# A change to a kernel

A Trainium2 kernel in raw Bass. Each change is traced through the code before it is run; then its result is given, and at the end why.

## The kernel

This version passes the check below.

~~~python
import concourse.bass as bass
from concourse import mybir
from contextlib import ExitStack
def modulated_linear_then_gru(
    nc: bass.Bass,
    x_cm: bass.AP,
    cond_cm: bass.AP,
    w_mod_cm: bass.AP,
    w_in_cm: bass.AP,
    w_rec_cm: bass.AP,
    w_out_cm: bass.AP,
    gate_bias: bass.AP,
    out_bias: bass.AP,
    out: bass.AP,
):
    fp32 = mybir.dt.float32
    bf16 = mybir.dt.bfloat16
    ALU = mybir.AluOpType
    ACT = mybir.ActivationFunctionType
    P = 128
    KC = x_cm.shape[1]
    C = P * KC
    B = cond_cm.shape[2]
    T = x_cm.shape[2] // B
    BLOCK = 16
    BC = BLOCK * B
    BODY = 2 * BLOCK
    ITERS = T // BODY
    NB = T // BLOCK
    GROUPS = 4
    GC = T * B // GROUPS
    PARTS = 3
    R, Z, G = 0, 1, 2
    EPS = 1e-8
    SCALE = float(C) ** -0.5
    ctx = ExitStack()
    with ctx:
        def sb(name, shape, dt=fp32):
            return ctx.enter_context(nc.sbuf_tensor(name, shape, dt))
        def pb(name):
            return ctx.enter_context(nc.psum_tensor(name, [P, 512], fp32))
        def sem(name):
            return ctx.enter_context(nc.semaphore(name))
        x = sb("x", [P, KC, T * B])
        x1 = sb("x1", [P, KC, (1 + NB + 1) * BC])
        cond = sb("cond", [P, KC, B])
        w_mod = sb("w_mod", [P, KC, C])
        w_in = sb("w_in", [P, 3, KC, C])
        w_rec = sb("w_rec", [P, 3, KC, C])
        w_rest = sb("w_rest", [P, 3, KC, C])
        w_part = [sb(f"w_part{i}", [P, 3, KC, C], bf16) for i in range(PARTS)]
        w_out = sb("w_out", [P, KC, C])
        bq = sb("bq", [P, KC])
        bias = sb("bias", [96, 3, C])
        bias_hi = sb("bias_hi", [96, 3, C], bf16)
        bias_rest = sb("bias_rest", [96, 3, C])
        bias_mid = sb("bias_mid", [96, 3, C], bf16)
        bias_rest2 = sb("bias_rest2", [96, 3, C])
        bias_parts = sb("bias_parts", [96, 3, C], bf16)
        ones = sb("ones", [96, BC], bf16)
        ys = sb("ys", [P, KC, B])
        ys_sq = sb("ys_sq", [P, KC, B])
        w_mod_sq = sb("w_mod_sq", [P, KC, C])
        d_sq = sb("d_sq", [P, KC, B])
        minus_half = sb("minus_half", [P, KC, B])
        d = sb("d", [P, KC, B])
        xs = sb("xs", [P, KC, T, B])
        lin = sb("lin", [P, KC, T, B])
        PART = 3 * B
        hidden = sb("hidden", [P, KC, BODY, PARTS * PART])
        r_hidden = sb("r_hidden", [P, KC, PARTS, B])
        r_gate = sb("r_gate", [P, KC, B])
        z_sum = sb("z_sum", [P, KC, B])
        z_pre = sb("z_pre", [P, KC, B])
        scan_mul = sb("scan_mul", [P, KC, PART])
        result = sb("result", [P, 2, KC, BC])
        hidden_bf = hidden[:, :, :, :].bitcast(bf16)
        r_hidden_bf = r_hidden[:, :, :, :].rearrange("p k g b -> p k (g b)").bitcast(bf16)
        every_chunk = slice(0, KC)
        def h_word(k, slot, part=0):
            return hidden[:, k, slot, PART * part + 2:PART * (part + 1):3]
        def h_parts(k, slot, lo, hi):
            return hidden_bf[:, k, slot, 2 * PART * lo + 5:2 * PART * hi:6]
        def rh_parts(k, lo, hi):
            return r_hidden_bf[:, k, 2 * B * lo + 1:2 * B * hi:2]
        chunk_bank = [[pb(f"chunk_bank{p}{k}") for k in range(KC)] for p in range(2)]
        z_bank = [pb(f"z_bank{p}") for p in range(2)]
        z_rec_bank = pb("z_rec_bank")
        y_bank = pb("y_bank")
        lin_bank = [chunk_bank[1], [z_bank[1], y_bank]]
        def pre(parity, gate, m, lo, hi):
            if gate == Z:
                return z_bank[parity][:, m * BC + lo * B:m * BC + hi * B]
            at = 0 if gate == R else BC
            return chunk_bank[parity][m][:, at + lo * B:at + hi * B]
        ld_cond, ld_wmod, ld_bias, ld_bq = sem("ld_cond"), sem("ld_wmod"), sem("ld_bias"), sem("ld_bq")
        ld_x = [sem(f"ld_x{i}") for i in range(GROUPS)]
        ld_win, ld_wrec, ld_wout = sem("ld_win"), sem("ld_wrec"), sem("ld_wout")
        dve_step = sem("dve_step")
        ys_ready = sem("ys_ready")
        wsq_ready = sem("wsq_ready")
        dsq_ready = sem("dsq_ready")
        d_sq_ready = sem("d_sq_ready")
        exponent_ready = sem("exponent_ready")
        d_ready = sem("d_ready")
        bias_ready = sem("bias_ready")
        part_ready = sem("part_ready")
        rest_ready = sem("rest_ready")
        xs_ready = sem("xs_ready")
        linp_ready = sem("linp_ready")
        lin_ready = sem("lin_ready")
        x1_ready = sem("x1_ready")
        y_ready = sem("y_ready")
        res_ready = sem("res_ready")
        stored = [sem(f"stored{q}") for q in range(2)]
        pre_r = [sem(f"pre_r{k}") for k in range(KC)]
        rec_z = sem("rec_z")
        pre_g = [sem(f"pre_g{k}") for k in range(KC)]
        r_ready = [sem(f"r_ready{k}") for k in range(KC)]
        g_ready = [sem(f"g_ready{k}") for k in range(KC)]
        rh_ready = [sem(f"rh_ready{k}") for k in range(KC)]
        rh_rest = sem("rh_rest")
        rh_rest2 = sem("rh_rest2")
        z_summed = sem("z_summed")
        pre_z = sem("pre_z")
        h_ready = [sem(f"h_ready{k}") for k in range(KC)]
        h_rest = [sem(f"h_rest{k}") for k in range(KC)]
        h_rest2 = sem("h_rest2")
        block = ctx.enter_context(nc.Block())
        @block.sync
        def _(sp):
            sp.dma_start(cond[:, :, :], cond_cm).then_inc(ld_cond, 16)
            for q in range(2):
                sp.sem_inc(stored[q], 16)
            sp.dma_start(x[:, :, 0:GC], x_cm[:, :, 0:GC]).then_inc(ld_x[0], 16)
            sp.dma_start(w_rec[:, :, :, :], w_rec_cm).then_inc(ld_wrec, 16)
            for i in range(1, GROUPS):
                at = slice(i * GC, (i + 1) * GC)
                sp.dma_start(x[:, :, at], x_cm[:, :, at]).then_inc(ld_x[i], 16)
            sp.dma_start(w_out[:, :, :], w_out_cm).then_inc(ld_wout, 16)
            def store(n, parity):
                sp.wait_ge(res_ready, (n + 1) * KC)
                sp.dma_start(out[:, :, bass.ds(n * BC, BC)], result[:, 1 - parity, :, :]
                             ).then_inc(stored[1 - parity], 16)
            with sp.Fori(0, ITERS) as it:
                for p in range(2):
                    store(it * 2 + p, p)
            store(NB, 0)
            sp.wait_ge(stored[0], 16 + 16 * ITERS)
            sp.wait_ge(stored[1], 16 + 16 * (ITERS + 1))
        @block.gpsimd
        def _(pool):
            nc.gpsimd.memset(minus_half[:, :, :], -0.5).then_inc(exponent_ready, 1)
            nc.gpsimd.memset(x1[:, :, 0:BC], 0.0)
            nc.gpsimd.memset(x1[:, :, (1 + NB) * BC:], 0.0).then_inc(x1_ready, 1)
            pool.wait_ge(exponent_ready, 1)
            pool.wait_ge(d_sq_ready, 1)
            nc.gpsimd.tensor_tensor(d[:, :, :], d_sq[:, :, :], minus_half[:, :, :], ALU.pow).then_inc(d_ready, 1)
            for i in range(GROUPS):
                pool.wait_ge(lin_ready, i + 1)
                for k in range(KC):
                    add = nc.gpsimd.tensor_tensor(
                        x1[:, k, BC + i * GC:BC + (i + 1) * GC],
                        lin[:, k, :, :].rearrange("p t b -> p (t b)")[:, i * GC:(i + 1) * GC],
                        x[:, k, i * GC:(i + 1) * GC], ALU.add)
                add.then_inc(x1_ready, 1)
        @block.scalar
        def _(act):
            act.dma_start(w_mod[:, :, :], w_mod_cm).then_inc(ld_wmod, 16)
            act.dma_start(bias[:, :, :], gate_bias).then_inc(ld_bias, 16)
            act.dma_start(w_in[:, :, :, :], w_in_cm).then_inc(ld_win, 16)
            act.dma_start(bq[:, :], out_bias).then_inc(ld_bq, 16)
            act.wait_ge(ld_wrec, 16)
            nc.scalar.activation(w_part[0][:, :, :, :], w_rec[:, :, :, :], ACT.Copy).then_inc(part_ready, 1)
            act.wait_ge(rest_ready, 1)
            nc.scalar.activation(w_part[1][:, :, :, :], w_rest[:, :, :, :], ACT.Copy).then_inc(part_ready, 1)
            with act.Fori(0, ITERS) as it:
                for s in range(BODY):
                    t = it * BODY + s
                    p, j = s // BLOCK, s % BLOCK
                    for k in range(KC):
                        act.wait_ge(pre_r[k], t + 1)
                        nc.scalar.activation(r_gate[:, k, :], pre(p, R, k, j, j + 1),
                                             ACT.Sigmoid).then_inc(r_ready[k], 1)
                    act.wait_ge(pre_z, t + 1)
                    nc.scalar.activation(scan_mul[:, :, 2::3], z_pre[:, :, :], ACT.Sigmoid, scale=-1.0)
                    for k in range(KC):
                        act.wait_ge(pre_g[k], t + 1)
                        nc.scalar.activation(hidden[:, k, (s - 1) % BODY, 3:3 + PART:3], pre(p, G, k, j, j + 1),
                                             ACT.Tanh).then_inc(g_ready[k], 1)
        @block.vector
        def _(dve):
            done = [0]
            def own(ins):
                done[0] += 1
                ins.then_inc(dve_step, 1)
                dve.wait_ge(dve_step, done[0])
            def split_h(slot, t1):
                for k in range(KC):
                    dve.wait_ge(h_ready[k], t1)
                    nc.vector.tensor_tensor(h_word(k, slot, 1), h_word(k, slot), h_parts(k, slot, 0, 1), ALU.subtract
                                            ).then_inc(h_rest[k], 1)
                dve.wait_ge(h_rest[1], t1)
                nc.vector.tensor_tensor(h_word(every_chunk, slot, 2), h_word(every_chunk, slot, 1),
                                        h_parts(every_chunk, slot, 1, 2), ALU.subtract).then_inc(h_rest2, 1)
                nc.vector.tensor_copy(hidden[:, :, slot, 4:4 + PART:3], h_word(every_chunk, slot))
            dve.wait_ge(ld_cond, 16)
            own(nc.vector.tensor_scalar(ys[:, :, :], cond[:, :, :], SCALE, None, ALU.mult))
            nc.vector.tensor_tensor(ys_sq[:, :, :], ys[:, :, :], ys[:, :, :], ALU.mult).then_inc(ys_ready, 1)
            dve.wait_ge(ld_wmod, 16)
            nc.vector.tensor_tensor(w_mod_sq[:, :, :], w_mod[:, :, :], w_mod[:, :, :], ALU.mult).then_inc(wsq_ready, 1)
            def scale_x(i):
                dve.wait_ge(ld_x[i], 16)
                steps = slice(i * T // GROUPS, (i + 1) * T // GROUPS)
                for k in range(KC):
                    mul = nc.vector.tensor_tensor(
                        xs[:, k, steps, :], x[:, k, i * GC:(i + 1) * GC].rearrange("p (t b) -> p t b", b=B),
                        ys[:, k, :].unsqueeze(1).to_broadcast([P, T // GROUPS, B]), ALU.mult)
                mul.then_inc(xs_ready, 1)
            def modulate(i):
                dve.wait_ge(linp_ready, i + 1)
                steps = slice(i * T // GROUPS, (i + 1) * T // GROUPS)
                for k in range(KC):
                    mul = nc.vector.tensor_tensor(
                        lin[:, k, steps, :], lin_bank[i % 2][k][:, :].rearrange("p (t b) -> p t b", b=B),
                        d[:, k, :].unsqueeze(1).to_broadcast([P, T // GROUPS, B]), ALU.mult)
                mul.then_inc(lin_ready, 1)
            scale_x(0)
            own(nc.vector.memset(hidden[:, :, :, :], 0.0))
            for k in range(KC):
                nc.vector.tensor_copy(h_word(k, BODY - 1), cond[:, k, :]).then_inc(h_ready[k], 1)
            dve.wait_ge(dsq_ready, 1)
            nc.vector.tensor_scalar(d_sq[:, :, :], z_rec_bank[:, 0:KC * B].rearrange("p (k b) -> p k b", k=KC),
                                    EPS, None, ALU.add).then_inc(d_sq_ready, 1)
            split_h(BODY - 1, 1)
            own(nc.vector.memset(scan_mul[:, :, :], 0.0))
            own(nc.vector.memset(scan_mul[:, :, 1::3], -1.0))
            own(nc.vector.memset(ones[:, :], 1.0))
            for i in range(1, GROUPS):
                scale_x(i)
                if i == 1:
                    dve.wait_ge(d_ready, 1)
                modulate(i - 1)
                if i == 1:
                    dve.wait_ge(ld_bias, 16)
                    own(nc.vector.tensor_copy(bias_hi[:, :, :], bias[:, :, :]))
                    own(nc.vector.tensor_tensor(bias_rest[:, :, :], bias[:, :, :], bias_hi[:, :, :], ALU.subtract))
                    own(nc.vector.tensor_copy(bias_mid[:, :, :], bias_rest[:, :, :]))
                    own(nc.vector.tensor_tensor(bias_rest2[:, :, :], bias_rest[:, :, :], bias_mid[:, :, :],
                                                ALU.subtract))
                    nc.vector.tensor_copy(bias_parts[0:32, :, :], bias_hi[0:32, :, :])
                    nc.vector.tensor_copy(bias_parts[32:64, :, :], bias_mid[32:64, :, :])
                    nc.vector.tensor_copy(bias_parts[64:96, :, :], bias_rest2[64:96, :, :]).then_inc(bias_ready, 1)
                if i == 2:
                    dve.wait_ge(part_ready, 1)
                    nc.vector.tensor_tensor(w_rest[:, :, :, :], w_rec[:, :, :, :], w_part[0][:, :, :, :],
                                            ALU.subtract).then_inc(rest_ready, 1)
            modulate(GROUPS - 1)
            dve.wait_ge(part_ready, 2)
            nc.vector.tensor_tensor(w_part[2][:, :, :, :], w_rest[:, :, :, :], w_part[1][:, :, :, :],
                                    ALU.subtract).then_inc(rest_ready, 1)
            dve.wait_ge(ld_bq, 16)
            def finish(it, n, parity, k):
                if k == 0:
                    dve.wait_ge(stored[1 - parity], it * 16 + 16)
                nc.vector.scalar_tensor_tensor(
                    out=result[:, 1 - parity, k, :], in0=y_bank[:, k * BC:(k + 1) * BC], scalar=bq[:, k:k + 1],
                    in1=x1[:, k, bass.ds(n * BC, BC)], op0=ALU.add, op1=ALU.add).then_inc(res_ready, 1)
            with dve.Fori(0, ITERS) as it:
                for s in range(BODY):
                    t = it * BODY + s
                    p, j = s // BLOCK, s % BLOCK
                    n = it * 2 + p
                    before = (s - 1) % BODY
                    for k in range(KC):
                        dve.wait_ge(r_ready[k], t + 1)
                        nc.vector.tensor_tensor(r_hidden[:, k, 0, :], r_gate[:, k, :], h_word(k, before),
                                                ALU.mult).then_inc(rh_ready[k], 1)
                    dve.wait_ge(rh_ready[1], t + 1)
                    nc.vector.tensor_tensor(r_hidden[:, :, 1, :], r_hidden[:, :, 0, :],
                                            r_hidden_bf[:, :, 1:2 * B:2], ALU.subtract).then_inc(rh_rest, 1)
                    dve.wait_ge(rec_z, t + 1)
                    nc.vector.tensor_reduce(
                        z_sum[:, :, :],
                        z_rec_bank[:, 0:KC * PARTS * B].rearrange("p (m g b) -> p m b g", m=KC, g=PARTS),
                        axis=mybir.AxisListType.X, op=ALU.add).then_inc(z_summed, 1)
                    dve.wait_ge(rh_rest, t + 1)
                    nc.vector.tensor_tensor(r_hidden[:, :, 2, :], r_hidden[:, :, 1, :],
                                            r_hidden_bf[:, :, 2 * B + 1:4 * B:2], ALU.subtract).then_inc(rh_rest2, 1)
                    dve.wait_ge(z_summed, t + 1)
                    nc.vector.tensor_tensor(
                        z_pre[:, :, :], z_sum[:, :, :],
                        z_bank[p][:, 0:KC * BC].rearrange("p (m c) -> p m c", m=KC)[:, :, j * B:(j + 1) * B],
                        ALU.add).then_inc(pre_z, 1)
                    if j in (8, 9):
                        if j == 8:
                            dve.wait_ge(y_ready, n + 1)
                        finish(it, n, p, j - 8)
                    for k in range(KC):
                        dve.wait_ge(g_ready[k], t + 1)
                        nc.vector.tensor_tensor_scan(hidden[:, k, s, 0:PART], scan_mul[:, k, :],
                                                     hidden[:, k, before, 2:2 + PART], 0.0, ALU.mult, ALU.add
                                                     ).then_inc(h_ready[k], 1)
                    split_h(s, t + 2)
            dve.wait_ge(y_ready, NB + 1)
            for k in range(KC):
                finish(ITERS, NB, 0, k)
        @block.tensor
        def _(pe):
            def product(cols, w, m, moving, first):
                for k in range(KC):
                    mm = nc.tensor.matmul(cols, w[:, k, m * P:(m + 1) * P], moving(k),
                                          start=(first and k == 0), stop=True, skip_group_check=True)
                return mm
            def in_tile(n, parity, gate, m, k):
                first = k == 0 and (gate == R or (gate == Z and m == 0))
                return nc.tensor.matmul(pre(parity, gate, m, 0, BLOCK), w_in[:, gate, k, m * P:(m + 1) * P],
                                        x1[:, k, bass.ds((n + 1) * BC, BC)],
                                        start=first, stop=True, skip_group_check=True)
            def in_bias(parity, gate, m):
                return nc.tensor.matmul(pre(parity, gate, m, 0, BLOCK), bias_parts[:, gate, m * P:(m + 1) * P],
                                        ones[:, :], start=False, stop=True, skip_group_check=True)
            def out_tile(parity, m, k):
                return nc.tensor.matmul(y_bank[:, m * BC:(m + 1) * BC], w_out[:, k, m * P:(m + 1) * P],
                                        h_word(k, slice(parity * BLOCK, (parity + 1) * BLOCK)),
                                        start=(m == 0 and k == 0), stop=True, skip_group_check=True)
            def rec(cols, gate, m, k, wp, moving, first=False):
                return nc.tensor.matmul(cols, w_part[wp][:, gate, k, m * P:(m + 1) * P], moving,
                                        start=first, stop=True, skip_group_check=True)
            pe.wait_ge(ys_ready, 1)
            pe.wait_ge(wsq_ready, 1)
            for m in range(KC):
                mm = product(z_rec_bank[:, m * B:(m + 1) * B], w_mod_sq, m, lambda k: ys_sq[:, k, :], m == 0)
            mm.then_inc(dsq_ready, 1)
            pe.wait_ge(ld_wmod, 16)
            for i in range(GROUPS):
                pe.wait_ge(xs_ready, i + 1)
                if i >= 2:
                    pe.wait_ge(lin_ready, i - 1)
                for m in range(KC):
                    mm = product(lin_bank[i % 2][m][:, :], w_mod, m,
                                 lambda k: xs[:, k, i * T // GROUPS:(i + 1) * T // GROUPS, :]
                                 .rearrange("p t b -> p (t b)"), True)
                mm.then_inc(linp_ready, 1)
                if i == 1:
                    pe.wait_ge(ld_win, 16)
                    pe.wait_ge(bias_ready, 1)
                    pe.wait_ge(x1_ready, 2)
                    for gate in (R, Z, G):
                        for m in range(KC):
                            for k in range(KC):
                                in_tile(0, 0, gate, m, k)
                            in_bias(0, gate, m)
            pe.wait_ge(lin_ready, GROUPS)
            pe.wait_ge(x1_ready, 1 + GROUPS)
            pe.wait_ge(part_ready, 2)
            pe.wait_ge(rest_ready, 2)
            pe.wait_ge(ld_wout, 16)
            OUT_AT = {1: (0, 0), 2: (0, 1), 3: (1, 0), 4: (1, 1)}
            IN_AT = {j: c for j, c in zip((0, 5, 6, 7, 8, 9, 10, 11, 12, 13, 14, 15),
                                          [(g, m, k) for g in (R, Z, G) for m in range(KC) for k in range(KC)])}
            FIRST_PART = ((0, 0), (1, 0), (0, 1), (1, 1))
            with pe.Fori(0, ITERS) as it:
                for s in range(BODY):
                    t = it * BODY + s
                    p, j = s // BLOCK, s % BLOCK
                    n = it * 2 + p
                    before = (s - 1) % BODY
                    for k, m in FIRST_PART:
                        if m == 0:
                            pe.wait_ge(h_ready[k], t + 1)
                        for wp in range(PARTS):
                            rec(pre(p, R, m, j, j + 1), R, m, k, wp, h_parts(k, before, 0, 1))
                    for k in range(KC):
                        pe.wait_ge(h_rest[k], t + 1)
                        for m in range(KC):
                            for wp in range(2):
                                rec(pre(p, R, m, j, j + 1), R, m, k, wp, h_parts(k, before, 1, 2))
                    pe.wait_ge(h_rest2, t + 1)
                    for m in range(KC):
                        for k in range(KC):
                            mm = rec(pre(p, R, m, j, j + 1), R, m, k, 0, h_parts(k, before, 2, 3))
                        mm.then_inc(pre_r[m], 1)
                    for m in range(KC):
                        for k in range(KC):
                            for wp in range(3):
                                mm = rec(z_rec_bank[:, m * PARTS * B:(m + 1) * PARTS * B], Z, m, k, wp,
                                         h_parts(k, before, 0, PARTS), m == 0 and k == 0 and wp == 0)
                    mm.then_inc(rec_z, 1)
                    for k, m in FIRST_PART:
                        if m == 0:
                            pe.wait_ge(rh_ready[k], t + 1)
                        for wp in range(PARTS):
                            rec(pre(p, G, m, j, j + 1), G, m, k, wp, rh_parts(k, 0, 1))
                    pe.wait_ge(rh_rest, t + 1)
                    for m in range(KC):
                        for k in range(KC):
                            for wp in range(2):
                                rec(pre(p, G, m, j, j + 1), G, m, k, wp, rh_parts(k, 1, 2))
                    pe.wait_ge(rh_rest2, t + 1)
                    for m in range(KC):
                        for k in range(KC):
                            mm = rec(pre(p, G, m, j, j + 1), G, m, k, 0, rh_parts(k, 2, 3))
                        mm.then_inc(pre_g[m], 1)
                    if j in OUT_AT:
                        m, k = OUT_AT[j]
                        if m == 0 and k == 0 and p == 1:
                            pe.wait_ge(res_ready, n * KC)
                        mm = out_tile(1 - p, m, k)
                        if m == KC - 1 and k == KC - 1:
                            mm.then_inc(y_ready, 1)
                    if j in IN_AT:
                        gate, m, k = IN_AT[j]
                        in_tile(n + 1, 1 - p, gate, m, k)
                        if k == KC - 1:
                            in_bias(1 - p, gate, m)
            for k in range(KC):
                pe.wait_ge(h_ready[k], T + 1)
            pe.wait_ge(res_ready, KC * NB)
            for m in range(KC):
                for k in range(KC):
                    mm = out_tile(1, m, k)
            mm.then_inc(y_ready, 1)
def kernel(**inputs):
    import numpy as np
    import concourse.bacc as bacc
    from concourse.bass_utils import run_bass_kernel_spmd
    def channel_major(a):
        return np.ascontiguousarray(np.asarray(a).T.reshape(-1, 128, a.shape[0]).transpose(1, 0, 2))
    x = np.asarray(inputs["x"])
    nb, nt, nch = x.shape
    w = {g: (inputs[f"L1_cond_Wx{g}"], inputs[f"L1_cond_Wh{g}"]) for g in "rzh"}
    bias = np.zeros((96, 3, nch), x.dtype)
    for i, g in enumerate("rzh"):
        for row in (0, 32, 64):
            bias[row, i] = inputs[f"L1_cond_bx{g}"]
            bias[row + 1, i] = inputs[f"L1_cond_bh{g}"]
    arrays = {
        "x_cm": channel_major(x.transpose(1, 0, 2).reshape(nt * nb, nch)),
        "cond_cm": channel_major(inputs["cond_1024"]),
        "w_mod_cm": channel_major(np.asarray(inputs["L0_cond_weight"]).T),
        "w_in_cm": np.ascontiguousarray(np.stack([channel_major(w[g][0]) for g in "rzh"], 1)),
        "w_rec_cm": np.ascontiguousarray(np.stack([channel_major(w[g][1]) for g in "rzh"], 1)),
        "w_out_cm": channel_major(inputs["L1_cond_Whq"]),
        "gate_bias": bias,
        "out_bias": np.ascontiguousarray(np.asarray(inputs["L1_cond_bhq"]).reshape(-1, 128).T),
    }
    nc = bacc.Bacc("TRN2", target_bir_lowering=False, num_devices=1)
    args = [nc.dram_tensor(k, a.shape, mybir.dt.from_np(a.dtype), kind="ExternalInput").ap() for k, a in arrays.items()]
    out = nc.dram_tensor("out_cm", (128, nch // 128, (nt + 16) * nb), mybir.dt.from_np(x.dtype), kind="ExternalOutput").ap()
    modulated_linear_then_gru(nc, *args, out)
    got = run_bass_kernel_spmd(nc, [arrays], core_ids=[0]).results[0]["out_cm"]
    return np.ascontiguousarray(got[:, :, 16 * nb:].reshape(128, nch // 128, nt, nb).transpose(3, 2, 1, 0).reshape(nb, nt, nch))
~~~

## The check

Each version is built for the chip and then run in the instruction-level simulator with its race detector on. The run must end, and the outputs must be finite and agree with the reference within bounds. A version can fail by a data race, a semaphore race, a deadlock, NaN or inf, wrong values, a read of memory that it has not written, or a refusal by the build. The simulator fills memory that was never written with NaN and refuses most reads of bytes that still belong to an earlier tile. The race detector takes semaphore waits and drains, with what follows from them, as order. Queue order serves between TensorE's matmuls and transposes, except in the row-tile case below; on another engine it does not order a compute instruction's write after an earlier compute instruction's read, whatever the distance. It also counts as data races, when nothing orders them, two engines on one PSUM bank and 32-partition quadrant, reads included; two matmuls from different row tiles of one tiling mode into one bank and quadrant; and two Pool instructions in which different Q7 cores both read or both write the same 16 partitions, the cores being counted from each operand's start partition. A wait on an engine's compute instruction covers its earlier compute instructions. Most reads of SBUF or PSUM bytes last written under another tensor's name are refused, padding included.

## Change 1, to the kernel above

~~~diff
--- before.py
+++ after.py
@@ -47,17 +47,20 @@
         w_mod = sb("w_mod", [P, KC, C])
         w_in = sb("w_in", [P, 3, KC, C])
         w_rec = sb("w_rec", [P, 3, KC, C])
-        w_rest = sb("w_rest", [P, 3, KC, C])
+        w_rec_rest = sb("w_rec_rest", [P, 3, KC, C])
+        w_rec_rest2 = sb("w_rec_rest2", [P, 3, KC, C])
+        w_in_rest = sb("w_in_rest", [P, 3, KC, C])
+        w_in_rest2 = sb("w_in_rest2", [P, 3, KC, C])
+        w_out_rest = sb("w_out_rest", [P, KC, C])
+        w_out_rest2 = sb("w_out_rest2", [P, KC, C])
+        x1_rest = sb("x1_rest", [P, KC, (1 + NB + 1) * BC])
+        x1_rest2 = sb("x1_rest2", [P, KC, (1 + NB + 1) * BC])
         w_part = [sb(f"w_part{i}", [P, 3, KC, C], bf16) for i in range(PARTS)]
         w_out = sb("w_out", [P, KC, C])
         bq = sb("bq", [P, KC])
-        bias = sb("bias", [96, 3, C])
-        bias_hi = sb("bias_hi", [96, 3, C], bf16)
-        bias_rest = sb("bias_rest", [96, 3, C])
-        bias_mid = sb("bias_mid", [96, 3, C], bf16)
-        bias_rest2 = sb("bias_rest2", [96, 3, C])
-        bias_parts = sb("bias_parts", [96, 3, C], bf16)
-        ones = sb("ones", [96, BC], bf16)
+        gate_bx_bh = sb("gate_bx_bh", [P, 2, 3, KC])
+        bias = sb("bias", [P, 3, KC])
+        z_in = sb("z_in", [P, 2, KC, BLOCK, B])
         ys = sb("ys", [P, KC, B])
         ys_sq = sb("ys_sq", [P, KC, B])
         w_mod_sq = sb("w_mod_sq", [P, KC, C])
@@ -74,6 +77,10 @@
         z_pre = sb("z_pre", [P, KC, B])
         scan_mul = sb("scan_mul", [P, KC, PART])
         result = sb("result", [P, 2, KC, BC])
+        def high(words):
+            return words.bitcast(bf16).rearrange(
+                {2: "p (c two) -> p c two", 3: "p k (c two) -> p k c two",
+                 4: "p g k (c two) -> p g k c two"}[len(words.shape)], two=2)[..., 1]
         hidden_bf = hidden[:, :, :, :].bitcast(bf16)
         r_hidden_bf = r_hidden[:, :, :, :].rearrange("p k g b -> p k (g b)").bitcast(bf16)
         every_chunk = slice(0, KC)
@@ -84,13 +91,13 @@
         def rh_parts(k, lo, hi):
             return r_hidden_bf[:, k, 2 * B * lo + 1:2 * B * hi:2]
         chunk_bank = [[pb(f"chunk_bank{p}{k}") for k in range(KC)] for p in range(2)]
-        z_bank = [pb(f"z_bank{p}") for p in range(2)]
+        z_bank = pb("z_bank")
         z_rec_bank = pb("z_rec_bank")
         y_bank = pb("y_bank")
-        lin_bank = [chunk_bank[1], [z_bank[1], y_bank]]
+        lin_bank = [chunk_bank[1], [z_rec_bank, y_bank]]
         def pre(parity, gate, m, lo, hi):
             if gate == Z:
-                return z_bank[parity][:, m * BC + lo * B:m * BC + hi * B]
+                return z_bank[:, m * BC + lo * B:m * BC + hi * B]
             at = 0 if gate == R else BC
             return chunk_bank[parity][m][:, at + lo * B:at + hi * B]
         ld_cond, ld_wmod, ld_bias, ld_bq = sem("ld_cond"), sem("ld_wmod"), sem("ld_bias"), sem("ld_bq")
@@ -104,8 +111,15 @@
         exponent_ready = sem("exponent_ready")
         d_ready = sem("d_ready")
         bias_ready = sem("bias_ready")
+        in0_ready = sem("in0_ready")
+        hidden_clear = sem("hidden_clear")
         part_ready = sem("part_ready")
         rest_ready = sem("rest_ready")
+        bulk_rest = sem("bulk_rest")
+        bulk_parts = sem("bulk_parts")
+        x1_own = sem("x1_own")
+        x1_parts = sem("x1_parts")
+        z_ready = sem("z_ready")
         xs_ready = sem("xs_ready")
         linp_ready = sem("linp_ready")
         lin_ready = sem("lin_ready")
@@ -132,6 +146,8 @@
             sp.dma_start(cond[:, :, :], cond_cm).then_inc(ld_cond, 16)
             for q in range(2):
                 sp.sem_inc(stored[q], 16)
+            for k in range(KC):
+                sp.sem_inc(g_ready[k], 1)
             sp.dma_start(x[:, :, 0:GC], x_cm[:, :, 0:GC]).then_inc(ld_x[0], 16)
             sp.dma_start(w_rec[:, :, :, :], w_rec_cm).then_inc(ld_wrec, 16)
             for i in range(1, GROUPS):
@@ -152,10 +168,15 @@
         def _(pool):
             nc.gpsimd.memset(minus_half[:, :, :], -0.5).then_inc(exponent_ready, 1)
             nc.gpsimd.memset(x1[:, :, 0:BC], 0.0)
+            nc.gpsimd.memset(hidden[:, :, BLOCK:BODY - 1, 2::3], 0.0).then_inc(hidden_clear, 1)
             nc.gpsimd.memset(x1[:, :, (1 + NB) * BC:], 0.0).then_inc(x1_ready, 1)
             pool.wait_ge(exponent_ready, 1)
             pool.wait_ge(d_sq_ready, 1)
             nc.gpsimd.tensor_tensor(d[:, :, :], d_sq[:, :, :], minus_half[:, :, :], ALU.pow).then_inc(d_ready, 1)
+            def split_weight(w, rest, rest2, nth):
+                nc.gpsimd.tensor_tensor(rest[...], w[...], high(w[...]), ALU.subtract).then_inc(bulk_rest, 1)
+                pool.wait_ge(bulk_rest, nth)
+                nc.gpsimd.tensor_tensor(rest2[...], rest[...], high(rest[...]), ALU.subtract).then_inc(bulk_parts, 1)
             for i in range(GROUPS):
                 pool.wait_ge(lin_ready, i + 1)
                 for k in range(KC):
@@ -164,16 +185,34 @@
                         lin[:, k, :, :].rearrange("p t b -> p (t b)")[:, i * GC:(i + 1) * GC],
                         x[:, k, i * GC:(i + 1) * GC], ALU.add)
                 add.then_inc(x1_ready, 1)
+                if i == 0:
+                    pool.wait_ge(ld_wout, 16)
+                    split_weight(w_out, w_out_rest, w_out_rest2, 1)
+                if i == 1:
+                    pool.wait_ge(ld_win, 16)
+                    split_weight(w_in, w_in_rest, w_in_rest2, 2)
+            pool.wait_ge(x1_ready, 1 + GROUPS)
+            with pool.Fori(0, NB) as n:
+                cols = bass.ds((n + 2) * BC, BC)
+                nc.gpsimd.tensor_tensor(x1_rest[:, :, cols], x1[:, :, cols], high(x1[:, :, :])[:, :, cols],
+                                        ALU.subtract).then_inc(x1_own, 1)
+                pool.wait_ge(x1_own, n + 1)
+                nc.gpsimd.tensor_tensor(x1_rest2[:, :, cols], x1_rest[:, :, cols], high(x1_rest[:, :, :])[:, :, cols],
+                                        ALU.subtract).then_inc(x1_parts, 1)
         @block.scalar
         def _(act):
             act.dma_start(w_mod[:, :, :], w_mod_cm).then_inc(ld_wmod, 16)
-            act.dma_start(bias[:, :, :], gate_bias).then_inc(ld_bias, 16)
+            act.dma_start(gate_bx_bh[:, :, :, :], gate_bias).then_inc(ld_bias, 16)
             act.dma_start(w_in[:, :, :, :], w_in_cm).then_inc(ld_win, 16)
             act.dma_start(bq[:, :], out_bias).then_inc(ld_bq, 16)
             act.wait_ge(ld_wrec, 16)
-            nc.scalar.activation(w_part[0][:, :, :, :], w_rec[:, :, :, :], ACT.Copy).then_inc(part_ready, 1)
+            nc.scalar.activation(w_part[0][:, :, :, :], high(w_rec[:, :, :, :]), ACT.Copy)
             act.wait_ge(rest_ready, 1)
-            nc.scalar.activation(w_part[1][:, :, :, :], w_rest[:, :, :, :], ACT.Copy).then_inc(part_ready, 1)
+            nc.scalar.activation(w_part[1][:, :, :, :], high(w_rec_rest[:, :, :, :]), ACT.Copy)
+            act.wait_ge(rest_ready, 2)
+            nc.scalar.activation(w_part[2][:, :, :, :], high(w_rec_rest2[:, :, :, :]), ACT.Copy
+                                 ).then_inc(part_ready, 1)
+            act.wait_ge(bias_ready, 1)
             with act.Fori(0, ITERS) as it:
                 for s in range(BODY):
                     t = it * BODY + s
@@ -181,13 +220,13 @@
                     for k in range(KC):
                         act.wait_ge(pre_r[k], t + 1)
                         nc.scalar.activation(r_gate[:, k, :], pre(p, R, k, j, j + 1),
-                                             ACT.Sigmoid).then_inc(r_ready[k], 1)
+                                             ACT.Sigmoid, bias=bias[:, R, k:k + 1]).then_inc(r_ready[k], 1)
                     act.wait_ge(pre_z, t + 1)
                     nc.scalar.activation(scan_mul[:, :, 2::3], z_pre[:, :, :], ACT.Sigmoid, scale=-1.0)
                     for k in range(KC):
                         act.wait_ge(pre_g[k], t + 1)
                         nc.scalar.activation(hidden[:, k, (s - 1) % BODY, 3:3 + PART:3], pre(p, G, k, j, j + 1),
-                                             ACT.Tanh).then_inc(g_ready[k], 1)
+                                             ACT.Tanh, bias=bias[:, G, k:k + 1]).then_inc(g_ready[k], 1)
         @block.vector
         def _(dve):
             done = [0]
@@ -226,39 +265,35 @@
                         d[:, k, :].unsqueeze(1).to_broadcast([P, T // GROUPS, B]), ALU.mult)
                 mul.then_inc(lin_ready, 1)
             scale_x(0)
-            own(nc.vector.memset(hidden[:, :, :, :], 0.0))
+            dve.wait_ge(ld_bias, 16)
+            own(nc.vector.tensor_tensor(bias[:, :, :], gate_bx_bh[:, 0, :, :], gate_bx_bh[:, 1, :, :], ALU.add))
+            nc.vector.memset(scan_mul[:, :, 0::3], 0.0)
+            nc.vector.memset(scan_mul[:, :, 1::3], -1.0).then_inc(bias_ready, 1)
             for k in range(KC):
                 nc.vector.tensor_copy(h_word(k, BODY - 1), cond[:, k, :]).then_inc(h_ready[k], 1)
             dve.wait_ge(dsq_ready, 1)
             nc.vector.tensor_scalar(d_sq[:, :, :], z_rec_bank[:, 0:KC * B].rearrange("p (k b) -> p k b", k=KC),
                                     EPS, None, ALU.add).then_inc(d_sq_ready, 1)
             split_h(BODY - 1, 1)
-            own(nc.vector.memset(scan_mul[:, :, :], 0.0))
-            own(nc.vector.memset(scan_mul[:, :, 1::3], -1.0))
-            own(nc.vector.memset(ones[:, :], 1.0))
             for i in range(1, GROUPS):
                 scale_x(i)
                 if i == 1:
                     dve.wait_ge(d_ready, 1)
                 modulate(i - 1)
-                if i == 1:
-                    dve.wait_ge(ld_bias, 16)
-                    own(nc.vector.tensor_copy(bias_hi[:, :, :], bias[:, :, :]))
-                    own(nc.vector.tensor_tensor(bias_rest[:, :, :], bias[:, :, :], bias_hi[:, :, :], ALU.subtract))
-                    own(nc.vector.tensor_copy(bias_mid[:, :, :], bias_rest[:, :, :]))
-                    own(nc.vector.tensor_tensor(bias_rest2[:, :, :], bias_rest[:, :, :], bias_mid[:, :, :],
-                                                ALU.subtract))
-                    nc.vector.tensor_copy(bias_parts[0:32, :, :], bias_hi[0:32, :, :])
-                    nc.vector.tensor_copy(bias_parts[32:64, :, :], bias_mid[32:64, :, :])
-                    nc.vector.tensor_copy(bias_parts[64:96, :, :], bias_rest2[64:96, :, :]).then_inc(bias_ready, 1)
                 if i == 2:
-                    dve.wait_ge(part_ready, 1)
-                    nc.vector.tensor_tensor(w_rest[:, :, :, :], w_rec[:, :, :, :], w_part[0][:, :, :, :],
+                    dve.wait_ge(ld_wrec, 16)
+                    nc.vector.tensor_tensor(w_rec_rest[:, :, :, :], w_rec[:, :, :, :], high(w_rec[:, :, :, :]),
                                             ALU.subtract).then_inc(rest_ready, 1)
             modulate(GROUPS - 1)
-            dve.wait_ge(part_ready, 2)
-            nc.vector.tensor_tensor(w_part[2][:, :, :, :], w_rest[:, :, :, :], w_part[1][:, :, :, :],
+            dve.wait_ge(rest_ready, 1)
+            nc.vector.tensor_tensor(w_rec_rest2[:, :, :, :], w_rec_rest[:, :, :, :], high(w_rec_rest[:, :, :, :]),
                                     ALU.subtract).then_inc(rest_ready, 1)
+            def take_z(parity, m):
+                nc.vector.tensor_scalar(z_in[:, parity, m, :, :].rearrange("p s b -> p (s b)"), z_bank[:, m * BC:(m + 1) * BC],
+                                        bias[:, Z, m:m + 1], None, ALU.add)
+            dve.wait_ge(in0_ready, 1)
+            for m in range(KC):
+                take_z(0, m)
             dve.wait_ge(ld_bq, 16)
             def finish(it, n, parity, k):
                 if k == 0:
@@ -290,14 +325,18 @@
                     dve.wait_ge(z_summed, t + 1)
                     nc.vector.tensor_tensor(
                         z_pre[:, :, :], z_sum[:, :, :],
-                        z_bank[p][:, 0:KC * BC].rearrange("p (m c) -> p m c", m=KC)[:, :, j * B:(j + 1) * B],
+                        z_in[:, p, :, j, :],
                         ALU.add).then_inc(pre_z, 1)
-                    if j in (8, 9):
-                        if j == 8:
+                    if j in (5, 6):
+                        if j == 5:
                             dve.wait_ge(y_ready, n + 1)
-                        finish(it, n, p, j - 8)
+                        finish(it, n, p, j - 5)
+                    if j in (9, 10):
+                        if j == 9:
+                            dve.wait_ge(z_ready, n + 1)
+                        take_z(1 - p, j - 9)
                     for k in range(KC):
-                        dve.wait_ge(g_ready[k], t + 1)
+                        dve.wait_ge(g_ready[k], t + 2)
                         nc.vector.tensor_tensor_scan(hidden[:, k, s, 0:PART], scan_mul[:, k, :],
                                                      hidden[:, k, before, 2:2 + PART], 0.0, ALU.mult, ALU.add
                                                      ).then_inc(h_ready[k], 1)
@@ -317,13 +356,37 @@
                 return nc.tensor.matmul(pre(parity, gate, m, 0, BLOCK), w_in[:, gate, k, m * P:(m + 1) * P],
                                         x1[:, k, bass.ds((n + 1) * BC, BC)],
                                         start=first, stop=True, skip_group_check=True)
-            def in_bias(parity, gate, m):
-                return nc.tensor.matmul(pre(parity, gate, m, 0, BLOCK), bias_parts[:, gate, m * P:(m + 1) * P],
-                                        ones[:, :], start=False, stop=True, skip_group_check=True)
             def out_tile(parity, m, k):
                 return nc.tensor.matmul(y_bank[:, m * BC:(m + 1) * BC], w_out[:, k, m * P:(m + 1) * P],
                                         h_word(k, slice(parity * BLOCK, (parity + 1) * BLOCK)),
                                         start=(m == 0 and k == 0), stop=True, skip_group_check=True)
+            PRODUCTS = ((0, 0), (1, 0), (2, 0), (0, 1), (1, 1), (0, 2))
+            W_IN = [high(w[:, :, :, :]) for w in (w_in, w_in_rest, w_in_rest2)]
+            X1 = [high(x[:, :, :]) for x in (x1, x1_rest, x1_rest2)]
+            W_OUT = [high(w[:, :, :]) for w in (w_out, w_out_rest, w_out_rest2)]
+            BULK = [("out", None, m, k, i) for m in range(KC) for k in range(KC) for i in range(6)] + \
+                [("in", gate, m, k, i) for gate in (Z, R, G) for m in range(KC) for k in range(KC) for i in range(6)]
+            def bulk(at, n, p):
+                what, gate, m, k, i = BULK[at]
+                wp, part = PRODUCTS[i]
+                cols = slice(m * P, (m + 1) * P)
+                first = k == 0 and i == 0
+                last = k == KC - 1 and m == KC - 1 and i == 5
+                if what == "out":
+                    mm = nc.tensor.matmul(y_bank[:, m * BC:(m + 1) * BC], W_OUT[wp][:, k, cols],
+                                          h_parts(k, slice((1 - p) * BLOCK, (2 - p) * BLOCK), part, part + 1),
+                                          start=(first and m == 0), stop=True, skip_group_check=True)
+                    if last:
+                        mm.then_inc(y_ready, 1)
+                else:
+                    if gate == Z and first and m == 0:
+                        pe.wait_ge(x1_parts, n + 1)
+                    mm = nc.tensor.matmul(pre(1 - p, gate, m, 0, BLOCK), W_IN[wp][:, gate, k, cols],
+                                          X1[part][:, k, bass.ds((n + 1 + 1) * BC, BC)],
+                                          start=first and (gate == R or (gate == Z and m == 0)),
+                                          stop=True, skip_group_check=True)
+                    if gate == Z and last:
+                        mm.then_inc(z_ready, 1)
             def rec(cols, gate, m, k, wp, moving, first=False):
                 return nc.tensor.matmul(cols, w_part[wp][:, gate, k, m * P:(m + 1) * P], moving,
                                         start=first, stop=True, skip_group_check=True)
@@ -344,76 +407,59 @@
                 mm.then_inc(linp_ready, 1)
                 if i == 1:
                     pe.wait_ge(ld_win, 16)
-                    pe.wait_ge(bias_ready, 1)
                     pe.wait_ge(x1_ready, 2)
                     for gate in (R, Z, G):
                         for m in range(KC):
                             for k in range(KC):
-                                in_tile(0, 0, gate, m, k)
-                            in_bias(0, gate, m)
+                                mm = in_tile(0, 0, gate, m, k)
+                    mm.then_inc(in0_ready, 1)
             pe.wait_ge(lin_ready, GROUPS)
-            pe.wait_ge(x1_ready, 1 + GROUPS)
-            pe.wait_ge(part_ready, 2)
-            pe.wait_ge(rest_ready, 2)
-            pe.wait_ge(ld_wout, 16)
-            OUT_AT = {1: (0, 0), 2: (0, 1), 3: (1, 0), 4: (1, 1)}
-            IN_AT = {j: c for j, c in zip((0, 5, 6, 7, 8, 9, 10, 11, 12, 13, 14, 15),
-                                          [(g, m, k) for g in (R, Z, G) for m in range(KC) for k in range(KC)])}
-            FIRST_PART = ((0, 0), (1, 0), (0, 1), (1, 1))
+            pe.wait_ge(part_ready, 1)
+            pe.wait_ge(bulk_parts, 2)
+            pe.wait_ge(hidden_clear, 1)
+            FIRST_PART = ((0, 0), (0, 1), (1, 0), (1, 1))
             with pe.Fori(0, ITERS) as it:
                 for s in range(BODY):
                     t = it * BODY + s
                     p, j = s // BLOCK, s % BLOCK
                     n = it * 2 + p
                     before = (s - 1) % BODY
-                    for k, m in FIRST_PART:
-                        if m == 0:
-                            pe.wait_ge(h_ready[k], t + 1)
-                        for wp in range(PARTS):
-                            rec(pre(p, R, m, j, j + 1), R, m, k, wp, h_parts(k, before, 0, 1))
-                    for k in range(KC):
-                        pe.wait_ge(h_rest[k], t + 1)
-                        for m in range(KC):
+                    def gate_products(gate, parts, done, ready, bank1_read, rest, rest2):
+                        for k, m in FIRST_PART:
+                            if m == 0:
+                                pe.wait_ge(ready[k], t + 1)
+                            elif k == 0:
+                                pe.wait_ge(bank1_read, t + 1)
+                            for wp in range(PARTS):
+                                rec(pre(p, gate, m, j, j + 1), gate, m, k, wp, parts(k, 0, 1))
+                        def second(m, k):
                             for wp in range(2):
-                                rec(pre(p, R, m, j, j + 1), R, m, k, wp, h_parts(k, before, 1, 2))
-                    pe.wait_ge(h_rest2, t + 1)
-                    for m in range(KC):
+                                rec(pre(p, gate, m, j, j + 1), gate, m, k, wp, parts(k, 1, 2))
+                        def third(m):
+                            for k in range(KC):
+                                mm = rec(pre(p, gate, m, j, j + 1), gate, m, k, 0, parts(k, 2, 3))
+                            mm.then_inc(done[m], 1)
                         for k in range(KC):
-                            mm = rec(pre(p, R, m, j, j + 1), R, m, k, 0, h_parts(k, before, 2, 3))
-                        mm.then_inc(pre_r[m], 1)
+                            if k < len(rest):
+                                pe.wait_ge(rest[k], t + 1)
+                            second(0, k)
+                        second(1, 0)
+                        pe.wait_ge(rest2, t + 1)
+                        third(0)
+                        second(1, 1)
+                        third(1)
+                    gate_products(R, lambda k, lo, hi: h_parts(k, before, lo, hi), pre_r, h_ready, g_ready[1],
+                                  h_rest, h_rest2)
                     for m in range(KC):
                         for k in range(KC):
                             for wp in range(3):
                                 mm = rec(z_rec_bank[:, m * PARTS * B:(m + 1) * PARTS * B], Z, m, k, wp,
                                          h_parts(k, before, 0, PARTS), m == 0 and k == 0 and wp == 0)
                     mm.then_inc(rec_z, 1)
-                    for k, m in FIRST_PART:
-                        if m == 0:
-                            pe.wait_ge(rh_ready[k], t + 1)
-                        for wp in range(PARTS):
-                            rec(pre(p, G, m, j, j + 1), G, m, k, wp, rh_parts(k, 0, 1))
-                    pe.wait_ge(rh_rest, t + 1)
-                    for m in range(KC):
-                        for k in range(KC):
-                            for wp in range(2):
-                                rec(pre(p, G, m, j, j + 1), G, m, k, wp, rh_parts(k, 1, 2))
-                    pe.wait_ge(rh_rest2, t + 1)
-                    for m in range(KC):
-                        for k in range(KC):
-                            mm = rec(pre(p, G, m, j, j + 1), G, m, k, 0, rh_parts(k, 2, 3))
-                        mm.then_inc(pre_g[m], 1)
-                    if j in OUT_AT:
-                        m, k = OUT_AT[j]
-                        if m == 0 and k == 0 and p == 1:
-                            pe.wait_ge(res_ready, n * KC)
-                        mm = out_tile(1 - p, m, k)
-                        if m == KC - 1 and k == KC - 1:
-                            mm.then_inc(y_ready, 1)
-                    if j in IN_AT:
-                        gate, m, k = IN_AT[j]
-                        in_tile(n + 1, 1 - p, gate, m, k)
-                        if k == KC - 1:
-                            in_bias(1 - p, gate, m)
+                    bulk(6 * j, n, p)
+                    gate_products(G, rh_parts, pre_g, rh_ready, r_ready[1], [rh_rest], rh_rest2)
+                    for i in range(1, 6):
+                        bulk(6 * j + i, n, p)
             for k in range(KC):
                 pe.wait_ge(h_ready[k], T + 1)
             pe.wait_ge(res_ready, KC * NB)
@@ -430,11 +476,6 @@
     x = np.asarray(inputs["x"])
     nb, nt, nch = x.shape
     w = {g: (inputs[f"L1_cond_Wx{g}"], inputs[f"L1_cond_Wh{g}"]) for g in "rzh"}
-    bias = np.zeros((96, 3, nch), x.dtype)
-    for i, g in enumerate("rzh"):
-        for row in (0, 32, 64):
-            bias[row, i] = inputs[f"L1_cond_bx{g}"]
-            bias[row + 1, i] = inputs[f"L1_cond_bh{g}"]
     arrays = {
         "x_cm": channel_major(x.transpose(1, 0, 2).reshape(nt * nb, nch)),
         "cond_cm": channel_major(inputs["cond_1024"]),
@@ -442,7 +483,8 @@
         "w_in_cm": np.ascontiguousarray(np.stack([channel_major(w[g][0]) for g in "rzh"], 1)),
         "w_rec_cm": np.ascontiguousarray(np.stack([channel_major(w[g][1]) for g in "rzh"], 1)),
         "w_out_cm": channel_major(inputs["L1_cond_Whq"]),
-        "gate_bias": bias,
+        "gate_bias": np.ascontiguousarray(np.stack(
+            [[inputs[f"L1_cond_b{a}{g}"].reshape(-1, 128) for g in "rzh"] for a in "xh"]).transpose(3, 0, 1, 2)),
         "out_bias": np.ascontiguousarray(np.asarray(inputs["L1_cond_bhq"]).reshape(-1, 128).T),
     }
     nc = bacc.Bacc("TRN2", target_bir_lowering=False, num_devices=1)
~~~

### Trace

1. Hunks in order.
 - Allocations: `w_rest` and the 96-partition bias buffers go. `w_*_rest`, `w_*_rest2`, `x1_rest`, `x1_rest2`, `gate_bx_bh`, `bias [P,3,KC]` and `z_in` arrive, with `high()`.
 - Banks: one `z_bank`; `lin_bank[1]` now uses `z_rec_bank` and `y_bank`.
 - Semaphores: `in0_ready`, `hidden_clear`, `bulk_*`, `x1_own`, `x1_parts`, `z_ready`.
 - SP: one increment on each `g_ready`.
 - Pool: clears part of `hidden`, splits weights, splits `x1` in a loop.
 - ACT: weight parts from high halves, and bias operands.
 - DVE: full memset of `hidden` removed, bias sum, `take_z`, `finish` at j=5,6, `g_ready` wait t+2.
 - PE: `bulk` replaces `out_tile`/`in_tile`/`in_bias` in the loop; `gate_products` reordered; several waits gone.
 - Host: bias layout.

2. Shapes. The indices imply KC=2, and `lin_bank` rearranged whole gives T*B=2048. B is not printed. Fixed tensors (x, xs, lin, three x1, weights, w_part) take about 151 KiB. B-dependent ones take about 3.6 KiB per unit of B. B=4 gives about 166 KiB and B=8 about 181 KiB. B=16 would come to about 209 KiB, above the roughly 208 KiB the Trainium skill's SBUF page calls usable. The total cannot be fixed from the printed lines; small B fits.

3. Who writes `hidden` without the full memset? At t=0 the scan reads slot 31, words `2:2+PART`. Words 2,5,.. come from the `cond` copy, words 3,6,..,PART from Tanh, and words 4,7,..,PART+1 from the copy in `split_h`. All are written. `h_parts(k, 31, 0, 3)` reads the high halves of words written by `h_word` parts 0, 1 and 2. `bulk` at n=0 reads slots 16..31. Slots 16..30 are covered by `memset(hidden[:, :, BLOCK:BODY - 1, 2::3]` over all 9B words, and slot 31 by `split_h`. PE waits `hidden_clear` and, before `bulk(0)`, `h_rest2`. The DVE scan into slot 16 comes far behind that PE wait.

4. `scan_mul`: 0::3 and 1::3 by memset, 2::3 by ACT before Tanh. DVE's later waits on its own `rh_ready` cover the memsets. Nothing is left unwritten.

5. Does SP's `sem_inc(g_ready[k], 1)` make a semaphore race? At t=0 PE waits `g_ready[1]` ≥ 1. ACT's first increment needs `pre_g`, which is behind that wait, so only SP's can meet it. DVE waits ≥ 2 at t=0, needing SP's 1 and ACT's 1, since ACT's second needs h of t=1. At t=5 PE's ≥ 6 is SP plus five. `g_ready[0]` has no PE wait, but SP increments before issuing `ld_x[0]`, on which DVE and then PE and ACT depend. Ordered.

6. Bank conflicts in `gate_products`. Step t writes `chunk_bank[p][0]` after `h_ready[0]` t+1, whose scan waited for Tanh k=0. Bank 1 comes after `bank1_read` = `g_ready[1]` t+1. In the G pass bank 0 waits `rh_ready[0]`, behind Sigmoid k=0, and bank 1 waits `r_ready[1]`. After `third(0)` increments, `second(1,1)` and `third(1)` touch bank 1 only, while ACT reads bank 0. Each m gets 3+3 first, 2+2 second and 1+1 third products before its increment.

7. `bulk` counting: 24 out + 72 in = 96 = 16*6. Out is j 0..3, Z 4..7, R 8..11, G 12..15. `y_ready` rises at 23, and `finish` waits at j=5. The next y_bank write is at j=0 of the next block, behind `h_ready` of j=6 and so behind both finishes, so the dropped `res_ready` wait is implied. `z_ready` rises at 47; `take_z` runs at j=9,10, and the next Z write is j=4 of the next block, behind later `h_ready`. At j=9,10 PE writes chunk banks of 1-p, never `z_bank`.

8. Start flags. R starts each chunk bank per m, before G, which starts nothing and overwrites columns with clear bits. Z starts at m=0 only; m=1 uses other, clear columns. `y_bank` behaves likewise. The Trainium skill's PSUM page states that `first_mm` clears the whole bank per quadrant; no open group is cleared.

9. `z_rec_bank` as a lin bank: it holds the d products first. DVE's `d_sq` read precedes `scale_x(1)`, and PE waits `xs_ready` 2 before i=1 writes it. The loop's first use is behind `lin_ready` GROUPS. Its z products are reduced before the next `h_ready`.

10. `x1` parts: Pool writes blocks 2..NB+1, and `bulk` reads block n+2 after `x1_parts` n+1. Block 2 at n=0 and block NB+1 at n=NB-1 (zeros from memset) both match. Pool waits its own `x1_ready` 5, then `x1_own` n+1 between dependent instructions. Does `finish` lose its order with x1, now PE no longer waits `x1_ready` 5? n=0 reads block 0, memset before `bulk_parts`, which PE awaited. n=1 waits `y_ready` 2, behind PE's `x1_parts` 1, which covers all adds.

11. Loads: `ld_wout` and `ld_win` are awaited by Pool before the splits, and PE waits `bulk_parts` 2. `part_ready` 1 sits on the third ACT copy and covers the earlier two. `w_rec_rest` is read by DVE after `rest_ready` 1 and by ACT likewise.

12. Preamble cycle? DVE's `in0_ready` wait needs PE's `x1_ready` 2, which needs `lin_ready` 1, issued earlier on DVE. The weight split after Pool's first add needs only DMAs. No cycle.

13. `z_in`: `take_z(0, m)` carries no increment; the t=0 reader is behind DVE's wait on its own `rh_ready[1]`, which covers earlier DVE instructions. `bias` is awaited through `own`, and by ACT through `bias_ready`.

14. Values. Truncating to the high half leaves 16 bits, then 8, so three bf16 parts hold an fp32 word. The six `PRODUCTS` drop only terms around 2^-24. Host bias `transpose(3,0,1,2)` gives [128,2,3,KC]. Z bias enters in `take_z`, R and G bias in ACT, each once. `in_tile(0, ...)` and the last `out_tile` stay fp32, their weights loaded.

15. Operand legality: Pool touches only SBUF; strided bf16 beside fp32 is element-aligned; PE operands are both bf16 in `bulk`; PSUM writes are fp32 from PE only.

16. Weighing: no fault found on any schedule. The riskiest access is PE's write to `chunk_bank[p][1]` near ACT's read, closed by `pe.wait_ge(bank1_read, t + 1)`. Residual risk lies in the unprinted B and in how the builder takes `high()` views. The forecast is a pass.

Verdict before the run: it passes the check (chance of passing: 85 in 100).

### Result

The version passed the check.

## Why change 1 passed

A near version failed with a data race:

~~~text
PsumBankConflict: PSUM bank conflict (core 0): PE WRITE(z_bank) and the earlier DVE READ(z_bank) both use PSUM bank 4, partitions 0-31, and nothing orders them: the earlier instruction is DVE instruction #22 and engine PE is only synchronized with DVE instructions through #19.
Prior Instruction I-602 : DVE TensorTensor wait:S[linp_ready]>=2 out=[dt.float32@lin_set+512:[[4096, 128], [1, 512]]] in=[dt.float32@z_bank_set:[[512, 128], [1, 512]], dt.float32@d_set:[[16, 128], [0, 64], [1, 8]]] op=AluOpType.mult 
[cut]
~~~

From that version to this one:

~~~diff
--- before.py
+++ after.py
@@ -95,5 +95,5 @@
         z_rec_bank = pb("z_rec_bank")
         y_bank = pb("y_bank")
-        lin_bank = [chunk_bank[1], [z_bank, y_bank]]
+        lin_bank = [chunk_bank[1], [z_rec_bank, y_bank]]
         def pre(parity, gate, m, lo, hi):
             if gate == Z:
@@ -194,5 +194,5 @@
             pool.wait_ge(x1_ready, 1 + GROUPS)
             with pool.Fori(0, NB) as n:
-                cols = bass.ds((n + 1) * BC, BC)
+                cols = bass.ds((n + 2) * BC, BC)
                 nc.gpsimd.tensor_tensor(x1_rest[:, :, cols], x1[:, :, cols], high(x1[:, :, :])[:, :, cols],
                                         ALU.subtract).then_inc(x1_own, 1)
~~~

The easiest break is the reduction from two z banks to one. At i == 1 PE fills `lin_bank[1]`, signals `linp_ready` and, after waiting only for `ld_win` and `x1_ready` 2, writes the first z products into `z_bank` through `in_tile(0, 0, gate, m, k)`. `x1_ready` 2 implies only `modulate(0)`. In the near version `lin_bank[1][0]` was also `z_bank`, so `modulate(1)` could still be reading it.

Its message shows this: the DVE multiply waits `linp_ready` >= 2, reads `z_bank` and writes `lin`. It is DVE instruction #22, with PE synchronized only through #19. The PE write is likely the first Z `in_tile`, as the message names only the bank. By the code, group i = 3 would also have overwritten the z products that `take_z(0, m)` needs (not run).

`lin_bank = [chunk_bank[1], [z_rec_bank, y_bank]]` prevents both. `z_rec_bank` is free after the `d_sq` read, which comes before the `xs_ready` 2 that PE awaits. Its loop use follows `lin_ready` GROUPS. The original kernel was protected by separate banks, `z_bank[1]` for lin and `z_bank[0]` for the first block.

The deciding rule, two engines on one bank and quadrant unordered, is in the check, the message and the Trainium skill's PSUM page.

On a chip. No chip run of this version is shown, and a pass in the simulator leaves that open.

The trace in hindsight. The forecast was right. Step 9 decided it, by ordering the first lin use of `z_rec_bank` behind the `d_sq` read and its loop use behind `lin_ready` GROUPS. It never asked what sharing `z_bank` would have done, and step 16 ranked `bank1_read` as riskiest instead.
Step 2, "B=8 to about 181 KiB": 151 KiB plus 8 * 3704 bytes is about 180 KiB. The message's access patterns give B = 8, so the space doubt closes.
Step 3, "over all 9B words": the `2::3` memset writes 3B of them, 24 of 72; `bulk` reads only those.
Step 14, "around 2^-24": with truncated parts, the largest dropped term can approach 2^-22.
The result settles the doubts of step 16, space and `high()` views, for build and simulator only.

To carry over. When a change merges PSUM banks or lends one to a setup phase, list every writer and reader of that bank across the phases. For each handover, find the wait that makes the new writer follow the last read on the other engine.
